# A change to a kernel

A Trainium2 kernel in raw Bass. Each change is traced through the code before it is run; then its result is given, and at the end why.

## The inputs

From the reference program:

~~~python
kernel_name = 'mk_adaln_d1_jaxref_r8_2b9e6b'
~~~

The reference program's inputs, by name, type and shape:

~~~text
L0_attn_x: float32 [16, 512, 128]
L0_attn_ln_g: float32 [128]
L0_attn_ln_b: float32 [128]
L0_attn_Wq: float32 [128, 1024]
L0_attn_Wk: float32 [128, 1024]
L0_attn_Wv: float32 [128, 1024]
L0_attn_Wo: float32 [1024, 128]
L0_ffn_w_gate: float32 [352, 128]
L0_ffn_w_up: float32 [352, 128]
L0_ffn_w_down: float32 [128, 352]
L0_c: float32 [16, 128]
L0_wmod: float32 [128, 768]
~~~

## The kernel

This version passes the check below. Parts that the changes do not touch are left out, as marked.

~~~python
from contextlib import ExitStack
from itertools import chain
import numpy as np
import concourse.bass as bass
from concourse import mybir
F32 = mybir.dt.float32
I32 = mybir.dt.int32
ALU = mybir.AluOpType
ACT = mybir.ActivationFunctionType
AX_X = mybir.AxisListType.X
P = 128
B = 16
NC = 4
D = 128
H = 16
HP = H // 2
DH = 64
R = 8
# ... lines 19 to 24 left out
FI = 352
# ... lines 26 to 31 left out
GB_N = 4
G = B // GB_N
T = GB_N * NC
HB = 32
# ... lines 36 to 43 left out
class Chain:
    def __init__(self, eng, sem):
        self.eng, self.sem, self.n, self.base = eng, sem, 0, 0
# ... lines 47 to 50 left out
    def wait(self, n=None):
        self.eng.wait_ge(self.sem, self.base + (self.n if n is None else n))
    def link(self, ins):
        self.inc(ins)
        self.wait()
def make_identity(nc, pool, ident, sem, count, value=1.0):
    nc.gpsimd.memset(ident, 0.0).then_inc(sem, 1)
    pool.wait_ge(sem, count + 1)
    nc.gpsimd.affine_select(out=ident, in_=ident, compare_op=ALU.not_equal, fill=value, base=0,
                            pattern=[[-1, ident.shape[1]]], channel_multiplier=1).then_inc(sem, 1)
# ... lines 61 to 65 left out
def token_stats(nc, ch, x, raw, mv, done, passed):
# ... lines 67 to 70 left out
        last = nc.vector.bn_aggr(mv[:, t], raw[:, t:t + 1])
    last.then_inc(done, 1)
def rsqrt_on_pool(nc, pool, rstd, var, nhalf, sem, n):
    nc.gpsimd.tensor_scalar(rstd, var, LN_EPS, None, ALU.add).then_inc(sem, 1)
# ... lines 75 to 80 left out
        at = 0
# ... lines 82 to 91 left out
        self.amax, self.scale, self.inv, self.raw, self.mv, self.rstd, self.nm = views
# ... lines 93 to 96 left out
        at = slice(n * GB_N, (n + 1) * GB_N)
        sp.dma_start(self.x[n % 2], s_x1[at].rearrange("b p c d -> p b c d")).then_inc(self.loaded[n % 2], 16)
    def load_md(self, sp, n, s_mod):
        at = slice(n * GB_N, (n + 1) * GB_N)
        sp.dma_start(self.md[n % 2], s_mod[at, SB:CB + 1, :].partition_broadcast(P)).then_inc(self.loaded[n % 2], 16)
    def pool(self, pool, n):
        pool.wait_ge(self.stat_ok, GB_N * (n + 1))
        rsqrt_on_pool(self.nc, pool, self.rstd, self.mv[:, :, :, 1], self.nhalf, self.pool_chain, n).then_inc(self.rstd_ok, 1)
    def vector(self, dve, ch, n, loads, src, passed):
        V, x, md = self.nc.vector, self.x[n % 2], self.md[n % 2]
# ... lines 107 to 118 left out
def front_pass(nc, x, ln_g, ln_b, c, wmod, s_mod, s_c, s_xnt, s_base):
    with ExitStack() as ctx:
        sb = lambda name, shape, dt=F32: ctx.enter_context(nc.sbuf_tensor("f_" + name, shape, dt))
        ps = lambda name, shape: ctx.enter_context(nc.psum_tensor("f_" + name, shape, F32))
        sem = lambda name: ctx.enter_context(nc.semaphore("f_" + name))
        S = 4
        ident = sb("ident", [P, P])
# ... lines 126 to 159 left out
        with nc.Block() as block:
# ... lines 161 to 213 left out
            def _(act):
# ... lines 215 to 220 left out
                def normalise(b, s, k):
                    act.wait_ge(nm_ok[k], b + 1)
                    src, dst = ((xs, hs), (hs, ns))[k]
# ... lines 224 to 246 left out
            def _(pe):
                pe.wait_ge(ident_ok, 2)
                pe.wait_ge(c_silu, 1)
                nc.tensor.transpose(p_ct[:], c_act[:], ident[0:B, 0:B]).then_inc(c_turned, 1)
# ... lines 251 to 273 left out
            def _(dve):
# ... lines 275 to 281 left out
                def neg_mean(b, s, k):
                    dve.wait_ge(rstd_ok[k], b + 1)
                    nc.vector.scalar_tensor_tensor(nm[k][:, s], mv[k][:, s, :, 0], -1.0, rstd[k][:, s],
                                                   ALU.mult, ALU.mult).then_inc(nm_ok[k], 1)
# ... lines 286 to 293 left out
                def make_xn(b, s, product):
                    dve.wait_ge(hat_ok[1], b + 1)
                    scaled = ch.inc(nc.vector.tensor_tensor(ns[s][:], ns[s][:], bcast(lng[:], 1, NC), ALU.mult))
                    ch.wait(product)
                    nc.vector.tensor_tensor(bs[s][:], bs[s][:], xs[s][:], ALU.add).then_inc(base_ok, 1)
                    ch.wait(scaled)
                    nc.vector.tensor_tensor(ns[s][:], ns[s][:], bcast(lnb[:], 1, NC), ALU.add).then_inc(xn_ok, 1)
# ... lines 301 to 324 left out
                nc.vector.tensor_scalar(mod[:, CB], mod[:, CB], 1.0, None, ALU.add).then_inc(mod_ready, 1)
# ... lines 326 to 329 left out
                first = ch.n
# ... lines 331 to 338 left out
def fp4_blocks(nc, ch, jobs):
    last = {}
    def each(instruction, first=False):
# ... lines 342 to 345 left out
    V = nc.vector
# ... lines 347 to 354 left out
    for k, (v, amax, scale, inv, step, done) in enumerate(jobs):
        ch.wait(last[k])
        V.tensor_tensor(v, v, bcast(scale, 2, QB), ALU.mult).then_inc(done, 1)
def fp4_weights(nc, ch, v, rows, nb, tmp):
    v3 = v[0:rows].rearrange("p (b k) -> p b k", k=QB)
    amax, scale, inv, mag, acc, t = (x[0:rows] for x in tmp)
    amax, scale, inv, err = amax[:, 0:nb], scale[:, 0:nb], inv[:, 0:nb], inv[:, 0:nb]
    mag, acc, t = (x[:, 0:nb * QB].rearrange("p (b k) -> p b k", k=QB) for x in (mag, acc, t))
    ch.link(nc.vector.tensor_reduce(amax, v3, op=ALU.max, axis=AX_X, apply_absolute_value=True))
# ... lines 364 to 379 left out
NQ = T * HP
RING = 8
class Units:
# ... lines 383 to 385 left out
    def fill(self, k=1, apart=False):
        at = [self.banks[(self.n + i) % RING] for i in range(k)]
        self.n += k
        if not (isinstance(self.base, int) and self.n <= RING):
            if apart:
# ... lines 391 to 395 left out
        bank = self.banks[self.n % RING]
# ... lines 397 to 401 left out
    def mark(self):
        return self.n
    def need(self, mark, apart=False):
        if apart:
            wait_apart(self.eng, self.emptied, self.base + mark, self.passed)
        else:
            self.eng.wait_ge(self.emptied, self.base + mark)
def main_pass(nc, Wq, Wk, Wv, Wo, w_gate, w_up, w_down, s_mod, s_c, s_xnt, s_base, s_x1, s_wgu, s_wdn, out):
    with ExitStack() as ctx:
        sb = lambda name, shape, dt=F32: ctx.enter_context(nc.sbuf_tensor("a_" + name, shape, dt))
        sem = lambda name: ctx.enter_context(nc.semaphore("a_" + name))
# ... lines 413 to 426 stand in the diff
        lead_blocks, schur_blocks = blocks[:, 0:3:2], blocks[:, 4:7:2]
        wkt, wvt, wqt = (blocks[:, i].rearrange("p (h m) -> p h m", m=P) for i in (1, 3, 5))
        recip, root, half = sb("recip", [P, 2, HB]), sb("root", [P, 2, HB]), sb("half", [P, 2, HB])
# ... lines 430 to 436 stand in the diff
        ffn_wd = w_rows[:, 2 * NW * D:2 * NW * D + FI]
        fp4_tmp = [w_tmp[:, FI * i:FI * i + FI] for i in range(3)]
        fp4_tmp = [w_tmp[:, 3 * FI + NBI * i:3 * FI + NBI * i + NBI] for i in range(3)] + fp4_tmp
        ya, yb = (sb(n, [P, NQ, R]) for n in ("ya", "yb"))
        basis = sb("basis", [P, R, 2, DH])
        norm, dinv, dots = sb("norm", [P, 2]), sb("dinv", [P, 2, R]), sb("dots", [P, R, 2])
# ... lines 443 to 449 stand in the diff
        filled, emptied, units_ok = sem("filled"), sem("emptied"), sem("units_ok")
        cg_in, cg_used = [sem(f"cg_in{i}") for i in range(2)], sem("cg_used")
        cc_in, cc_used = sem("cc_in"), sem("cc_used")
# ... lines 453 to 458 stand in the diff
        base_ok, y_out, x1_ok, saved = sem("base_ok"), sem("y_out"), sem("x1_ok"), sem("saved")
        ffn_w_in, ffn_w_ok, ffn_w_saved = sem("ffn_w_in"), sem("ffn_w_ok"), sem("ffn_w_saved")
        pool_chain, dve_chain, passed = sem("pool_chain"), sem("dve_chain"), sem("passed")
        def region(x, *shapes):
            flat = x.rearrange("p q c -> p (q c)") if len(x.shape) == 3 else x
# ... lines 464 to 476 left out
        hx = region(gram, (GB_N, NC, D), (GB_N, NC, D))
        hmd = [region(blocks[:, i], (GB_N, 2, D))[0] for i in (0, 2)]
        w_in, w_in_down, y0, hht_, x2 = region(kept, (2 * NW, D), (FI,), tokens, (NW, NC * P), tokens)
        hht = hht_.rearrange("p k (t m) -> p k t m", m=P)
        y1, ht = region(blocks[:, 4], tokens, tokens)
        x0, x1 = region(blocks[:, 6], tokens, tokens)
        sg, up, w_gu, gb0, gb1, gb2, ga3 = region(scaled[:], wide, wide, (2, FI), (1, D), (1, D), (1, D), (1, D))
        hh0, hh1, w_dn, q_amax, q_scale, q_inv, base1 = region(work[:], wide, wide, (NW, D), (NC * NBI,), (NC * NBI,), (NC * NBI,), tokens)
# ... lines 485 to 491 stand in the diff
        gram_free, kept_read, wk_read, nhalf_ok = sem("gram_free"), sem("kept_read"), sem("wk_read"), sem("nhalf_ok")
        rows_in, x_in = sem("rows_in"), [sem(f"x_in{i}") for i in range(3)]
        gate_ok, hh_ok, hhq_ok, y_in, done_ok = (sem(n) for n in ("gate_ok", "hh_ok", "hhq_ok", "y_in", "done_ok"))
        out_saved = [sem(f"out_saved{i}") for i in range(2)]
        last_in = sem("last_in")
        EARLY = (G - 1) * GB_N
        def rows(s, half):
# ... lines 499 to 504 stand in the diff
            def done(self, last):
                last.then_inc(filled, 1)
            def weights(self):
                self.pe.wait_ge(weights_in, 16 * 4)
                for w in (wk, wv, None):
                    for half in range(2):
                        bank = self.u.fill()
                        for i in range(4):
                            hp = 4 * half + i
                            src = xa[:, hp, :] if w is None else w[:, 2 * hp:2 * hp + 2, :].rearrange("p h d -> p (h d)")
                            last = nc.tensor.transpose(bank[:, i * P:(i + 1) * P], src, ident[:])
                        self.done(last)
            def gram_stage(self, g):
                def load_and_scale(tp):
# ... lines 519 to 521 left out
                    for i in range(2):
                        for half in range(2):
                            bank = self.u.fill()
                            last = nc.tensor.matmul(bank[:], cg[bb % 2][:, 2 * (tp % 2) + i], wk[:, 8 * half:8 * half + 8, :].rearrange("p h d -> p (h d)"),
                                                    start=True, stop=True)
                            self.done(last)
                    self.at["ck", tp] = self.u.mark()
                def project(tp):
                    self.u.need(self.at["ck", tp])
                    if tp % 2 == 1:
                        self.pe.sem_inc(cg_used, 1)
                    for half in range(2):
                        bank = self.u.fill()
                        for i in range(4):
                            for s in range(2):
                                h = 2 * (4 * half + i) + s
                                last = nc.tensor.matmul(bank[rows(s, None), i * P:(i + 1) * P].rearrange("p (t c) -> p t c", t=2), wk[:, h, :],
                                                        ck[tp % 2][:, :, h * DH:(h + 1) * DH], start=True, stop=True)
                        self.done(last)
                load_and_scale(0)
                yield
                for tp in range(T // 2):
                    if tp + 1 < T // 2:
                        load_and_scale(tp + 1)
                        yield
                    project(tp)
                    yield
                self.at["gram"] = self.u.mark()
            def grams_read(self):
# ... lines 551 to 557 stand in the diff
                self.pe.sem_inc(wk_read, 1)
            def turn_rows(self):
                self.pe.wait_ge(rows_in, 16 * (2 * NW + 1))
                for i in range(2):
                    bank = self.u.fill()
                    for k, (at, n) in enumerate(FI_CHUNKS):
                        last = nc.tensor.transpose(bank[:, at:at + n], w_in[0:n, NW * i + k], ident[0:n, 0:n])
                    self.done(last)
                bank = self.u.fill()
                for k, (at, n) in enumerate(FI_CHUNKS):
                    last = nc.tensor.transpose(bank[0:n, k * D:(k + 1) * D], w_in_down[:, at:at + n], ident[:])
                self.done(last)
                self.at["rows"] = self.u.mark()
                yield
            def gate_up(self, b):
                if b % GB_N == 0:
                    self.pe.wait_ge(hidden.ready, b // GB_N + 1)
                bank = self.u.fill()
                for t in range(NC):
                    last = nc.tensor.transpose(bank[:, t * P:(t + 1) * P], hx[b // GB_N % 2][:, b % GB_N, t], ident[:])
                self.done(last)
                m = self.u.mark()
                yield
                if b == 0:
                    self.u.need(self.at["rows"])
                self.u.need(m)
                for t in range(NC):
                    for i in range(2):
                        bank = self.u.fill()
                        last = nc.tensor.matmul(bank[:, 0:FI], ht[:, t], w_gu[:, i], start=True, stop=True)
                        self.done(last)
                    yield
            def down(self, b):
# ... lines 591 to 600 left out
                for t in range(NC):
                    for k, (at, n) in enumerate(FI_CHUNKS):
                        last = nc.tensor.matmul(bank[:, t * P:(t + 1) * P], hht[0:n, k, t], w_dn[0:n, k], start=(k == 0), stop=(k == NW - 1))
                self.done(last)
                yield
            def to_problems(self, src, mark):
                self.u.need(mark)
                for jb in range(HB // 4):
                    bank = self.u.fill()
                    for i in range(4):
                        last = nc.tensor.transpose(bank[:, i * P:(i + 1) * P], src[:, :, 4 * jb + i], ident[:])
                    self.done(last)
                    if jb % 2 == 1:
                        yield
            def from_problems(self, first):
                rows_ = blocks[:, first:first + 4].rearrange("p b (c r) -> p (b c) r", r=HB)
                for rb in range(HB // 4):
                    bank = self.u.fill()
                    for i in range(4):
                        last = nc.tensor.transpose(bank[:, i * P:(i + 1) * P], rows_[:, :, 4 * rb + i], ident[:])
                    self.done(last)
            def lead_extract(self, g):
                yield from self.to_problems(leads, self.at["gram"])
# ... lines 624 to 627 left out
            def scale_rows(self, k, stationary, moving):
                two = self.u.fill(2, apart=True)
                for i in range(8):
                    for c in range(4):
                        for s in range(2):
                            q = 32 * k + 8 * c + i
                            last = nc.tensor.matmul(two[s][HB * c:HB * c + HB, i * DH:(i + 1) * DH], stationary(s, q), moving(s, q),
# ... lines 635 to 654 stand in the diff
                def scale(k):
                    return self.scale_rows(k, lambda s, q: work[rows(s, 0), q, :],
                                           lambda s, q: beside(eyes[0][rows(s, 0)], gram[rows(s, 0), q, :]))
                marks = [scale(0)]
                for k in range(NQ // 32):
# ... lines 660 to 667 stand in the diff
                self.at["sback"] = self.u.mark()
            def assemble(self, g):
                self.u.need(self.at["sback"], apart=True)
                def scale(k):
                    return self.scale_rows(k, lambda s, q: work[rows(s, 1), q, :],
                                           lambda s, q: beside(kept[rows(s, 1), q, :], eyes[1][rows(s, 1)]))
                marks = [scale(0)]
                for k in range(NQ // 32):
# ... lines 676 to 682 stand in the diff
                for tb in range(T // 4):
                    bank = self.u.fill()
                    for i in range(4):
                        t = 4 * tb + i
                        last = nc.tensor.matmul(bank[:, i * P:(i + 1) * P], cc[:, t], src(t), start=True, stop=True)
                    self.done(last)
# ... lines 689 to 692 left out
            def down_to_heads(self, w, src, mark):
                self.u.need(mark)
                for half in range(2):
                    bank = self.u.fill()
                    for i in range(4):
                        for s in range(2):
                            h = 2 * (4 * half + i) + s
                            last = nc.tensor.matmul(bank[rows(s, None), i * P:(i + 1) * P].rearrange("p (t r) -> p t r", r=R), w[:, h, :],
                                                    src[:, :, h * R:(h + 1) * R], start=True, stop=True)
                    self.done(last)
# ... lines 703 to 705 left out
            def up_to_model(self, w, src, mark):
                self.u.need(mark)
                for k in range(2):
                    two = self.u.fill(2)
                    for b in range(2):
                        for i in range(4):
                            hp = 4 * k + i
                            last = nc.tensor.matmul(two[b][:, i * P:(i + 1) * P].rearrange("p (t r) -> p t r", r=R), w[rows(b, None), hp, :],
                                                    src[rows(b, None)].rearrange("p (t h) r -> p t h r", h=HP)[:, :, hp, :],
                                                    start=True, stop=True)
                        self.done(last)
# ... lines 717 to 725 stand in the diff
                            for s in range(2):
                                q = 32 * k + 8 * c + i
                                last = nc.tensor.matmul(two[s][32 * c:32 * c + R, i * DH:(i + 1) * DH], src[rows(s, None), q, :],
                                                        pair[rows(s, None), q, :], start=True, stop=True)
                    last.then_inc(filled, 2)
                    return self.u.mark()
                marks = [products(0)]
                yield
                for k in range(NQ // 32):
                    if k + 1 < NQ // 32:
                        marks.append(products(k + 1))
                        yield
                    self.u.need(marks[k])
                    for half in range(2):
                        bank = self.u.fill()
                        for i in range(4):
                            last = nc.tensor.transpose(bank[:, i * P:(i + 1) * P], via[:, 8 * (k % 2) + 4 * half + i], ident[:])
                        self.done(last)
                    mark = self.u.mark()
                    yield
                return mark
            def subspace(self, g):
# ... lines 748 to 754 stand in the diff
                m = yield from self.apply_inverse(ya, m, xa)
                self.u.need(m)
                yield from self.turn(lambda r: yb[:, :, r])
            def turn(self, src):
                for rb in range(R // 4):
                    bank = self.u.fill()
                    for i in range(4):
                        last = nc.tensor.transpose(bank[:, i * P:(i + 1) * P], src(4 * rb + i), ident[:])
                    self.done(last)
# ... lines 764 to 766 left out
            def output(self, g):
                self.pe.wait_ge(basis_out, g + 1)
                mz = yield from self.turn(lambda r: basis[:, r].rearrange("p s d -> p (s d)"))
                mp = yield from self.up_to_model(wqt, yb, mz)
                m = yield from self.apply_inverse(yb, mz, xb)
                m = yield from self.up_to_model(wkt, ya, m)
                m = yield from self.moments(lambda t: xa[:, t], m)
                self.u.need(m)
                self.pe.sem_inc(cc_used, 1)
                m = yield from self.down_to_heads(wv, xb, m)
                m = yield from self.up_to_model(wo, yb, m)
                for buf, mark in ((xc, mp), (xa, m)):
                    self.u.need(mark)
                    for tb in range(T // 4):
                        bank = self.u.fill()
                        for i in range(4):
                            last = nc.tensor.transpose(bank[:, i * P:(i + 1) * P], buf[:, 4 * tb + i], ident[:])
                        self.done(last)
# ... lines 785 to 787 left out
                for c in range(NC):
# ... lines 789 to 794 left out
                    for bb in range(GB_N):
                        t = NC * bb + c
                        last = nc.tensor.matmul(bank[:, bb * P:(bb + 1) * P], xc[:, t], xa[:, t], start=(c == 0), stop=True,
                                                skip_group_check=True)
# ... lines 799 to 811 left out
        class Scalar:
# ... lines 813 to 856 left out
            def move(self, out, view, scale=1.0):
                nc.scalar.activation(out, view, ACT.Copy, scale=scale).then_inc(emptied, 1)
            def flag(self, sem_):
                self.act.wait_ge(emptied, self.u.base + self.u.n)
                self.act.sem_inc(sem_, 1)
# ... lines 862 to 866 left out
            def gram_stage(self, g):
# ... lines 868 to 872 left out
                def g_units(tp):
                    for half in range(2):
# ... lines 875 to 878 left out
                        self.move(of(gram), columns[:, :, :, HB:DH])
                ck_units(0)
                yield
                for tp in range(T // 2):
                    if tp + 1 < T // 2:
# ... lines 884 to 887 left out
            def to_problems(self, block_, h, done):
                for jb in range(HB // 4):
                    bank = self.u.empty()
                    self.move(by_columns(block_)[:, :, 4 * jb:4 * jb + 4, :].rearrange("p s j i -> p j s i"),
                              bank[:].rearrange("p (j s h i) -> p j s h i", j=4, s=2, h=2)[:, :, :, h])
                    if jb == HB // 4 - 1:
                        self.flag(done)
                    if jb % 2 == 1:
                        yield
            def from_problems(self, dst):
                for jb in range(HB // 4):
                    bank = self.u.empty()
                    self.move(dst[:, :, 4 * jb:4 * jb + 4], bank[:].rearrange("p (j q) -> p q j", j=4))
            def lead_extract(self, g):
                yield from self.to_problems(lead_blocks, 0, lead_in)
            def lead_return(self, g):
                self.from_problems(work)
            def scale_rows(self, k):
                for s in range(2):
                    bank = self.u.empty()
                    at = (2 * k + s) * 8
                    self.move(scaled[:, at:at + 8], bank[:].rearrange("p (q c) -> p q c", c=DH))
# ... lines 910 to 929 stand in the diff
                    self.move(dst[:, 4 * tb:4 * tb + 4], bank[:].rearrange("p (t d) -> p t d", d=D))
                    if tb % 2 == 1:
                        yield
            def heads(self, dst):
                for half in range(2):
                    bank = self.u.empty()
                    self.move(dst[:].rearrange("p (t h) r -> p h t r", h=HP)[:, 4 * half:4 * half + 4], bank[:].rearrange("p (h t r) -> p h t r", h=4, r=R))
                yield
            def model(self, dst, scale=1.0):
                for k in range(2):
                    for b in range(2):
                        bank = self.u.empty()
                        self.move(dst[:].rearrange("p t (h s r) -> p s h t r", s=2, r=R)[:, b, 4 * k:4 * k + 4],
                                  bank[:].rearrange("p (h t r) -> p h t r", h=4, r=R), scale)
                    yield
            def inverse(self, dst, via):
                def products(k):
                    for s in range(2):
                        bank = self.u.empty()
                        self.move(via[:, 8 * (k % 2):8 * (k % 2) + 8, s * DH:(s + 1) * DH], bank[:].rearrange("p (i d) -> p i d", d=DH))
                products(0)
                yield
                for k in range(NQ // 32):
                    if k + 1 < NQ // 32:
                        products(k + 1)
                        yield
                    for half in range(2):
                        bank = self.u.empty()
                        self.move(dst[:, 32 * k:32 * k + 32].rearrange("p (c i) r -> p i c r", c=4)[:, 4 * half:4 * half + 4],
                                  bank[:].rearrange("p (i c z) -> p i c z", i=4, c=4)[:, :, :, 0:R])
                    yield
            def turned(self, dst):
                for rb in range(R // 4):
                    bank = self.u.empty()
                    self.move(dst[:, :, 4 * rb:4 * rb + 4], bank[:].rearrange("p (r q) -> p q r", r=4))
                yield
            def subspace(self, g):
                self.act.wait_ge(ffn_w_saved, 16 * (2 * NW + 1))
                yield from self.tiles(xa)
                yield from self.heads(ya)
                yield from self.inverse(yb, xb)
                yield from self.model(xa)
                yield from self.tiles(xb)
                yield from self.heads(ya)
                yield from self.inverse(yb, xa)
                for rb in range(R // 4):
                    bank = self.u.empty()
                    self.move(basis[:, 4 * rb:4 * rb + 4].rearrange("p r s d -> p r (s d)"), bank[:].rearrange("p (r c) -> p r c", r=4))
                self.flag(basis_in)
                yield
            def output(self, g):
                yield from self.turned(yb)
                self.act.wait_ge(saved, g * 16 * GB_N + 16 * GB_N)
                yield from self.model(xc, SCALE)
                yield from self.inverse(ya, xb)
                yield from self.model(xa)
                yield from self.tiles(xb)
                yield from self.heads(yb)
                yield from self.model(xa)
                yield from self.tiles(xc)
                yield from self.tiles(xa)
                for c in range(NC):
                    bank = self.u.empty()
                    self.move(xb[:].rearrange("p (b c) d -> p b c d", c=NC)[:, :, c], bank[:].rearrange("p (b d) -> p b d", d=D))
                    yield
                for bb in range(GB_N):
                    bank = self.u.empty()
                    self.move(xc[:, NC * bb:NC * bb + NC], bank[:].rearrange("p (c d) -> p c d", d=D))
                    self.flag(y_out)
# ... lines 999 to 1003 left out
        def straight(steps):
            for _ in steps:
                pass
        orders = {}
        def woven(e, *parts):
            done, order = [0] * len(parts), []
# ... lines 1010 to 1077 left out
        with nc.Block() as block:
            @block.sync
            def _(sp):
                sp.dma_start(wk[:], Wk.rearrange("k (h d) -> k h d", h=H)).then_inc(weights_in, 16)
                sp.dma_start(wv[:], Wv.rearrange("k (h d) -> k h d", h=H)).then_inc(weights_in, 16)
                sp.dma_start(xa[:, 0:HP, :], Wq.rearrange("k (h d) -> k h d", h=HP)).then_inc(weights_in, 16)
# ... lines 1084 to 1092 left out
                def tail(g):
                    for bb in range(GB_N):
                        b = g * GB_N + bb
                        sp.wait_ge(x1_ok, b + 1)
                        sp.dma_start(base_in[:], s_base[b]).then_inc(base_ok, 16)
                        sp.dma_start(ga[:], s_mod[b, GA:GA + 1, :].partition_broadcast(P)).then_inc(base_ok, 16)
# ... lines 1099 to 1101 left out
                def last_base(bb):
                    b = EARLY + bb
                    sp.dma_start(bases[bb], s_base[b]).then_inc(last_in, 16)
                    sp.dma_start(gas[bb], s_mod[b, GA:GA + 1, :].partition_broadcast(P)).then_inc(last_in, 16)
# ... lines 1106 to 1117 left out
                def store(g, bb):
                    sp.wait_ge(x1_ok, g * GB_N + bb + 2)
                    sp.dma_start(s_x1[g * GB_N + bb], xc[:, NC * bb:NC * bb + NC]).then_inc(saved, 16)
# ... lines 1121 to 1128 left out
                for i, (buf, at, n) in enumerate(ffn_w):
                    sp.dma_start(s_wgu[i // NW, at:at + n, :], buf[0:n]).then_inc(ffn_w_saved, 16)
                sp.dma_start(s_wdn, ffn_wd).then_inc(ffn_w_saved, 16)
# ... lines 1132 to 1141 left out
                sp.wait_ge(saved, 16 * GB_N * (G - 1))
# ... lines 1143 to 1148 left out
                for i, (buf, at, n) in enumerate(ffn_w):
                    sp.dma_start(w_in[0:n, i], s_wgu[i // NW, at:at + n, :]).then_inc(rows_in, 16)
                sp.dma_start(w_in_down, s_wdn).then_inc(rows_in, 16)
                sp.wait_ge(saved, 16 * GB_N * G)
# ... lines 1153 to 1156 left out
                for b in range(B):
# ... lines 1158 to 1160 left out
                    if b == 1:
                        sp.wait_ge(hidden.used, 1)
# ... lines 1163 to 1168 left out
                    if b == GB_N + 1:
                        sp.wait_ge(hidden.used, 2)
# ... lines 1171 to 1174 left out
            def _(pool):
                make_identity(nc, pool, ident[:], ident_ok, 0)
# ... lines 1177 to 1181 left out
                nc.gpsimd.memset(half[:], 0.5).then_inc(nhalf_ok, 1)
                pool.wait_ge(nhalf_ok, 2)
                def roots(n):
                    for i, (a, b) in enumerate(ROOTS):
                        pool.wait_ge(pivots_ok, n * 3 + (i - 2))
                        nc.gpsimd.tensor_tensor(root[:, :, a:b], recip[:, :, a:b], half[:, :, a:b], ALU.pow).then_inc(roots_ok, 1)
                def combine(g):
                    for bb in range(GB_N):
                        b, y = g * GB_N + bb, xc[:, NC * bb:NC * bb + NC]
                        pool.wait_ge(y_out, b + 1)
                        pool.wait_ge(base_ok, b * 32 + 32)
                        nc.gpsimd.tensor_tensor(y, y, ga[:].to_broadcast([P, NC, D]), ALU.mult).then_inc(pool_chain, 1)
                        pool.wait_ge(pool_chain, b + 1)
                        nc.gpsimd.tensor_tensor(y, y, base_in[:], ALU.add).then_inc(x1_ok, 1)
                def combine_last():
                    pool.wait_ge(last_in, 32 * GB_N)
                    for bb in range(GB_N):
                        b, y = EARLY + bb, xc[:, NC * bb:NC * bb + NC]
                        pool.wait_ge(y_out, b + 1)
                        nc.gpsimd.tensor_tensor(y, y, gas[bb].to_broadcast([P, NC, D]), ALU.mult).then_inc(pool_chain, 1)
                        pool.wait_ge(pool_chain, b + 1)
                        nc.gpsimd.tensor_tensor(y, y, bases[bb], ALU.add).then_inc(x1_ok, 1)
                def lengths(g):
# ... lines 1205 to 1219 stand in the diff
            @block.scalar
            def _(act):
                run(act, Scalar(act))
            @block.tensor
            def _(pe):
# ... lines 1225 to 1227 left out
            def _(dve):
# ... lines 1229 to 1235 left out
                def factor(block_, n, done):
                    m = by_columns(block_)
                    diagonal = block_[:, :, 0:HB * HB:HB + 1]
                    space = {"near": 0, "left": 2 * KEPT * HB, "right": 2 * KEPT * (HB + KEPT)}
                    def strip(j, which):
                        low = min(j // KEPT, 1) * KEPT
                        if j < KEPT:
                            i, c = {"near": ((j + 1, KEPT), (0, HB)), "left": ((KEPT, HB), (0, j)), "right": ((KEPT, HB), (KEPT, HB))}[which]
                        else:
                            i, c = {"near": ((j + 1, HB), (KEPT, HB)), "left": ((j + 1, HB), (0, KEPT)), "right": ((0, 0), (0, 0))}[which]
# ... lines 1246 to 1257 left out
                    def add(j, which, ready):
# ... lines 1259 to 1270 left out
                    inverse = pivot(0, settled)
                    for j in range(HB):
                        end = KEPT if j < KEPT else HB
                        ch.wait(inverse)
# ... lines 1275 to 1293 left out
                        if j + 1 < KEPT:
                            inverse = pivot(j + 1, settled)
                            add(j, "left", left)
                            add(j, "right", right)
                        elif j + 1 == KEPT:
                            settled = add(j, "right", right)
                            add(j, "left", left)
                            inverse = pivot(j + 1, settled)
                        elif j + 1 < HB:
                            settled = add(j, "near", near)
                            add(j, "left", left)
                            inverse = pivot(j + 1, settled)
                    ch.wait(inverse)
# ... lines 1307 to 1311 left out
                    V.tensor_tensor(m[:, :, KEPT:HB, KEPT:HB], m[:, :, KEPT:HB, KEPT:HB], bcast(root[:, :, KEPT:HB], 2, KEPT), ALU.mult).then_inc(done, 1)
# ... lines 1313 to 1318 left out
                def orthogonalise(g):
                    dve.wait_ge(basis_in, g + 1)
                    for k in range(R):
# ... lines 1322 to 1330 left out
                        if n:
                            rest = basis[:, k + 1:]
                            pr = prod[:, 0:n * 2 * DH].rearrange("p (n s d) -> p n s d", s=2, d=DH)
                            ch.link(V.tensor_tensor(wvec[:], u, bcast(dinv[:, :, k], 2, DH), ALU.mult))
                            ch.link(V.tensor_tensor(pr.rearrange("p n s d -> p n (s d)"), rest.rearrange("p n s d -> p n (s d)"),
                                                    bcast(wvec[:].rearrange("p s d -> p (s d)"), 1, n), ALU.mult))
                            ch.link(V.tensor_reduce(dots[:, 0:n], pr, op=ALU.add, axis=AX_X))
                            for s in range(2):
                                ch.inc(V.tensor_tensor(pr[:, :, s], bcast(dots[:, 0:n, s], 2, DH), bcast(u[:, s], 1, n), ALU.mult))
                            ch.wait()
                            ch.link(V.tensor_tensor(rest, rest, pr, ALU.subtract))
                    dve.wait_ge(lengths_ok, g * 2 + 2)
                    for s in range(2):
                        last = V.tensor_tensor(basis[:, :, s], basis[:, :, s], bcast(length[:, s], 2, DH), ALU.mult)
                    last.then_inc(basis_out, 1)
                def quantise(b):
                    dve.wait_ge(gate_ok, b + 1)
                    V.tensor_tensor(hh[b % 2], sg, up, ALU.mult).then_inc(hh_ok, 1)
                    dve.wait_ge(hh_ok, b + 1)
                    jobs = []
                    for half_ in range(2):
                        nb = NC * NBI // 2
                        amax, scale, inv = (x[:, half_ * nb:(half_ + 1) * nb] for x in (q_amax, q_scale, q_inv))
                        v = hh[b % 2][:, half_ * NC // 2:(half_ + 1) * NC // 2].rearrange("p t (b k) -> p (t b) k", k=QB)
                        step = outer_all[:, half_ * nb * QB:(half_ + 1) * nb * QB].rearrange("p (b k) -> p b k", k=QB)
                        jobs.append((v, amax, scale, inv, step, hhq_ok))
                    fp4_blocks(nc, ch, jobs)
                def finish(b):
                    i, y = b % 3, ys[b % 2]
                    x = xs[i] if b < EARLY else xc[:, NC * (b - EARLY):NC * (b - EARLY) + NC]
                    dve.wait_ge(y_in, b + 1)
                    early, late = len(range(i, min(b + 1, EARLY), 3)), len(range(i, b + 1, 3))
# ... lines 1363 to 1376 stand in the diff
                dve.wait_ge(ffn_w_in, 16 * (2 * NW + 1))
                for buf, at, n in ffn_w[:4]:
                    ch.link(fp4_weights(nc, ch, buf, n, NBF, fp4_tmp))
                lead(0)
                for buf, at, n in ffn_w[4:]:
# ... lines 1382 to 1384 left out
                first = ch.n
                with dve.Fori(0, G - 1) as g:
                    ch.base, ch.n = g * LINKS, first
# ... lines 1388 to 1390 left out
                    made = ch.n - first
                assert made == LINKS
                ch.base, ch.n = (G - 1) * LINKS, first
                schur(G - 1)
                for n in range(2):
                    hidden.vector(dve, ch, n, 2, hx[n], passed)
# ... lines 1397 to 1400 left out
                hidden.vector(dve, ch, 2, 4, hx[0], passed)
                orthogonalise(G - 1)
# ... lines 1403 to 1406 left out
                dve.wait_ge(hidden.used, 2)
# ... lines 1408 to 1436 left out
~~~

## The check

Each version is built for the chip and then run in the instruction-level simulator with its race detector on. The run must end, and the outputs must be finite and agree with the reference within bounds. A version can fail by a data race, a semaphore race, a deadlock, NaN or inf, wrong values, a read of memory that it has not written, or a refusal by the build. The simulator fills memory that was never written with NaN and refuses most reads of bytes that still belong to an earlier tile.

## Change 1, to the kernel above

~~~diff
--- before.py
+++ after.py
@@ -413,14 +413,14 @@
         ident, decay = sb("ident", [P, P]), sb("decay", [P, P])
         wk, wv = sb("wk", [P, H, DH]), sb("wv", [P, H, DH])
         wo = sb("wo", [P, HP, D])
-        solve = sb("solve", [P, 2 * NQ * HB + 2 * HB])
+        solve = sb("solve", [P, 3 * NQ * HB + 2 * HB])
         halves = solve[:, HB:HB + 2 * NQ * HB].rearrange("p (z q c) -> p z q c", z=2, c=HB)
         kept, gram = halves[:, 0], halves[:, 1]
         eyes = [solve[:, 0:HB], solve[:, HB + 2 * NQ * HB:2 * HB + 2 * NQ * HB]]
         work, pair = sb("work", [P, NQ, HB]), sb("pair", [P, NQ, DH])
         scaled = sb("scaled", [P, NQ // 2, DH])
         leads = scaled[:].rearrange("p q (z c) -> p (q z) c", z=2)
-        minus = [sb(f"minus{h}", [P, P]) for h in range(2)]
+        rest = solve[:, 2 * NQ * HB + 2 * HB:].rearrange("p (q c) -> p q c", c=HB)
         ck = [work[:, NQ // 2 * i:NQ // 2 * (i + 1), :].rearrange("p (t h) c -> p t (h c)", t=2) for i in range(2)]
         blocks = sb("blocks", [P, 7, HB * HB])
         by_columns = lambda x: x.rearrange("p b (c r) -> p b c r", r=HB)
@@ -430,7 +430,8 @@
         outer_all = sb("outer", [P, 4 * KEPT * HB])
         cg = [sb(f"cg{i}", [P, NC, D]) for i in range(2)]
         cc = sb("cc", [P, T, D])
-        xa, xb, xc = (sb(n, [P, T, D]) for n in ("xa", "xb", "xc"))
+        xa, xb = (rest[:, NQ // 2 * i:NQ // 2 * (i + 1)].rearrange("p q c -> p (q c)").rearrange("p (t d) -> p t d", d=D) for i in range(2))
+        xc = sb("xc", [P, T, D])
         NW = len(FI_CHUNKS)
         w_rows, w_tmp = xb[:].rearrange("p t d -> p (t d)"), xc[:].rearrange("p t d -> p (t d)")
         ffn_w = [(w_rows[:, D * i:D * i + D], *FI_CHUNKS[i % NW]) for i in range(2 * NW)]
@@ -443,7 +444,7 @@
         wvec, length = sb("wvec", [P, 2, DH]), sb("length", [P, 2, R])
         prod = outer_all
         xnt = [sb(f"xnt{i}", [P, NC, D]) for i in range(GB_N)]
-        base_in, ga = sb("base_in", [P, NC, D]), sb("ga", [P, 1, D])
+        base_in, ga, ga1, ga2 = sb("base_in", [P, NC, D]), sb("ga", [P, 1, D]), sb("ga1", [P, 1, D]), sb("ga2", [P, 1, D])
         nhalf = sb("nhalf", [P, GB_N, NC])
         banks = [ctx.enter_context(nc.psum_tensor(f"a_bank{i}", [P, BANK], F32)) for i in range(RING)]
         ident_ok, weights_in, consts_ok = sem("ident_ok"), sem("weights_in"), sem("consts_ok")
@@ -453,6 +454,7 @@
         lead_in, lead_out = sem("lead_in"), sem("lead_out")
         pivots_ok, roots_ok = sem("pivots_ok"), sem("roots_ok")
         schur_in, schur_out = sem("schur_in"), sem("schur_out")
+        squares_ok, complement_ok, sums_ok, inverse_ok = (sem(n) for n in ("squares_ok", "complement_ok", "sums_ok", "inverse_ok"))
         basis_in, basis_out = sem("basis_in"), sem("basis_out")
         xnt_in, xnt_used = [sem(f"xnt_in{i}") for i in range(GB_N)], sem("xnt_used")
         norms_ok, lengths_ok = sem("norms_ok"), sem("lengths_ok")
@@ -485,7 +487,7 @@
         base2, base3 = region(wk[:], tokens, tokens)
         hh, ys, xs, gb = [hh0, hh1], [y0, y1], [x0, x1, x2], [gb0, gb1, gb2]
         bases = [base_in[:], base1, base2, base3]
-        gas = [ga[:]] + [m[:].rearrange("p (u d) -> p u d", u=1) for m in minus] + [ga3]
+        gas = [ga[:], ga1[:], ga2[:], ga3]
         small = [c[:].rearrange("p c d -> p (c d)") for c in cg]
         small_at = lambda at, n: small[at // BANK][:, at % BANK:at % BANK + n]
         hidden = HiddenInput(nc, sem, hx, hmd, outer_all[:], small_at, nhalf[:])
@@ -499,6 +501,8 @@
             return slice(s * DH, s * DH + DH) if half is None else slice(s * DH + half * HB, s * DH + half * HB + HB)
         def beside(first, second):
             return bass.AP(first.tensor, first.offset, [first.ap[0], [second.offset - first.offset, 2], first.ap[1]])
+        def apart(first, second):
+            return bass.AP(first.tensor, first.offset, [first.ap[0], first.ap[1], [second.offset - first.offset, 2], first.ap[2]])
         class Tensor:
             def __init__(self, pe):
                 self.pe, self.u, self.at, self.order = pe, Units(pe, banks, filled, emptied, passed), {}, []
@@ -551,7 +555,7 @@
                 self.u.need(self.u.mark())
                 self.pe.sem_inc(gram_free, 1)
             def kept_free(self):
-                self.u.need(self.u.mark())
+                self.pe.wait_ge(inverse_ok, G * (NQ // 32))
                 self.pe.sem_inc(kept_read, 1)
             def wk_free(self):
                 self.u.need(self.u.mark())
@@ -635,20 +639,14 @@
                                                     start=True, stop=True)
                 last.then_inc(filled, 2)
                 return self.u.mark()
-            def squares(self, k, half, mask, known):
+            def squares(self, k):
                 four = self.u.fill(4, apart=True)
-                for c in range(4):
-                    at = 32 * k + 8 * c
-                    nc.tensor.matmul(four[c][:].rearrange("p (q z c) -> p q z c", z=2, c=HB)[:, :, half], mask[:], known[:, at:at + 8, :],
-                                     start=True, stop=False, skip_group_check=True)
                 for i in range(8):
                     for c in range(4):
                         for s in range(2):
                             both = scaled[HB * c:HB * c + HB, (2 * k + s) * 8 + i, :]
-                            last = nc.tensor.matmul(four[c][rows(s, None), i * DH:(i + 1) * DH], both, both, start=False, stop=True,
-                                                    skip_group_check=True)
+                            last = nc.tensor.matmul(four[c][rows(s, None), i * DH:(i + 1) * DH], both, both, start=True, stop=True)
                 last.then_inc(filled, 4)
-                return self.u.mark()
             def schur(self, g):
                 self.pe.wait_ge(units_ok, 1)
                 self.u.need(self.at["lead"], apart=True)
@@ -660,8 +658,9 @@
                     if k + 1 < NQ // 32:
                         marks.append(scale(k + 1))
                     self.u.need(marks[k], apart=True)
-                    m = self.squares(k, 1, minus[1], gram)
-                straight(self.to_problems(gram, m))
+                    self.squares(k)
+                self.pe.wait_ge(complement_ok, g * (NQ // 32) + NQ // 32)
+                straight(self.to_problems(gram, self.u.mark()))
             def schur_return(self, g):
                 self.pe.wait_ge(schur_out, g + 1)
                 self.from_problems(3)
@@ -676,7 +675,7 @@
                     if k + 1 < NQ // 32:
                         marks.append(scale(k + 1))
                     self.u.need(marks[k], apart=True)
-                    self.squares(k, 0, minus[0], kept)
+                    self.squares(k)
             def moments(self, src, mark):
                 if mark is not None:
                     self.u.need(mark)
@@ -717,9 +716,11 @@
                     mark = self.u.mark()
                     yield
                 return mark
-            def apply_inverse(self, src, mark, via):
+            def apply_inverse(self, src, mark, via, made=None):
                 self.u.need(mark, apart=True)
                 def products(k):
+                    if made is not None:
+                        self.pe.wait_ge(inverse_ok, made + k + 1)
                     two = self.u.fill(2, apart=True)
                     for i in range(8):
                         for c in range(4):
@@ -748,7 +749,7 @@
                 self.pe.wait_ge(cc_in, (g + 1) * 16 * GB_N)
                 m = yield from self.moments(lambda t: wv[:, :, 0:R], None)
                 m = yield from self.down_to_heads(wk, xa, m)
-                m = yield from self.apply_inverse(ya, m, xb)
+                m = yield from self.apply_inverse(ya, m, xb, g * (NQ // 32))
                 m = yield from self.up_to_model(wvt, yb, m)
                 m = yield from self.moments(lambda t: xa[:, t], m)
                 m = yield from self.down_to_heads(wk, xb, m)
@@ -910,20 +911,21 @@
             def squares(self, k, dst, scale=1.0):
                 for at in range(32 * k, 32 * k + 32, 8):
                     bank = self.u.empty()
-                    self.move(dst[:, at:at + 8], bank[:].rearrange("p (q z c) -> p q z c", z=2, c=HB), scale)
-            def solved(self, dst, scale=1.0):
+                    self.move(dst(at), bank[:].rearrange("p (q z c) -> p q z c", z=2, c=HB), scale)
+            def solved(self, dst, done, scale=1.0):
                 self.scale_rows(0)
                 for k in range(NQ // 32):
                     if k + 1 < NQ // 32:
                         self.scale_rows(k + 1)
                     self.squares(k, dst, scale)
+                    self.flag(done)
             def schur(self, g):
-                self.solved(halves.rearrange("p z q c -> p q z c"), -1.0)
+                self.solved(lambda at: apart(kept[:, at:at + 8], rest[:, at:at + 8]), squares_ok, -1.0)
                 straight(self.to_problems(schur_blocks, 1, schur_in))
             def schur_return(self, g):
                 self.from_problems(work)
             def assemble(self, g):
-                self.solved(pair[:].rearrange("p q (z c) -> p q z c", z=2))
+                self.solved(lambda at: pair[:, at:at + 8].rearrange("p q (z c) -> p q z c", z=2), sums_ok)
             def tiles(self, dst):
                 for tb in range(T // 4):
                     bank = self.u.empty()
@@ -1205,15 +1207,37 @@
                     for i, (a, b) in enumerate(LENGTHS):
                         pool.wait_ge(norms_ok, g * 2 + (i + 1))
                         nc.gpsimd.tensor_tensor(length[:, :, a:b], dinv[:, :, a:b], half[:, :, a:b], ALU.pow).then_inc(lengths_ok, 1)
-                roots(1)
-                roots(2)
-                with pool.Fori(0, G - 1) as g:
-                    roots(g * 2 + 3)
-                    lengths(g)
-                    roots(g * 2 + 4)
+                def complement(g):
+                    for k in range(NQ // 32):
+                        at = slice(32 * k, 32 * k + 32)
+                        pool.wait_ge(squares_ok, g * (NQ // 32) + k + 1)
+                        nc.gpsimd.tensor_tensor(gram[:, at], gram[:, at], rest[:, at], ALU.add).then_inc(complement_ok, 1)
+                def inverse(g):
+                    for k in range(NQ // 32):
+                        at = slice(32 * k, 32 * k + 32)
+                        pool.wait_ge(sums_ok, g * (NQ // 32) + k + 1)
+                        for s in range(2):
+                            corner = pair[rows(s, 0), at, 0:HB]
+                            last = nc.gpsimd.tensor_tensor(corner, corner, kept[rows(s, 0), at], ALU.subtract)
+                        last.then_inc(inverse_ok, 1)
+                def upto_schur(g):
+                    roots(g * 2 + 1)
+                    complement(g)
+                    if not isinstance(g, int) or g:
+                        lengths(g - 1)
+                    roots(g * 2 + 2)
+                upto_schur(0)
+                inverse(0)
+                with pool.Fori(0, G - 2) as g:
+                    upto_schur(g + 1)
+                    inverse(g + 1)
                     combine(g)
-                for n in range(G - 1):
-                    hidden.pool(pool, n)
+                upto_schur(G - 1)
+                hidden.pool(pool, 0)
+                inverse(G - 1)
+                hidden.pool(pool, 1)
+                combine(G - 2)
+                hidden.pool(pool, 2)
                 lengths(G - 1)
                 combine_last()
                 hidden.pool(pool, G - 1)
@@ -1363,14 +1387,10 @@
                     dve.wait_ge(x_in[i], 16 * (early + late))
                     ch.link(V.tensor_tensor(y, y, gb[i].to_broadcast([P, NC, D]), ALU.mult))
                     V.tensor_tensor(y, y, x, ALU.add).then_inc(done_ok, 1)
-                for tile in minus:
-                    last = V.memset(tile[:], 0.0)
-                ch.link(last)
                 dve.wait_ge(ident_ok, 2)
                 for s in range(2):
                     for h in range(2):
                         at = rows(s, h)
-                        V.tensor_scalar(minus[h][at, at], ident[at, at], -1.0, None, ALU.mult)
                         for eye in eyes:
                             last = V.tensor_copy(eye[at], ident[at, at])
                 last.then_inc(units_ok, 1)
~~~

### Trace

1. Hunks in order.
   - `solve` grows by NQ*HB; `rest` is its new tail; `minus` goes.
   - `xa`, `xb` become the two halves of `rest`; `xc` stays a tensor of its own.
   - `ga1`, `ga2` added and used in `gas`.
   - Four semaphores: `squares_ok`, `complement_ok`, `sums_ok`, `inverse_ok`.
   - Helper `apart` builds a 4-D access pattern.
   - `kept_free` waits on `inverse_ok`.
   - Tensor `squares` loses the mask matmul and uses `start=True`; `schur` waits on `complement_ok`; `assemble` and `apply_inverse` adapted (`made`).
   - Scalar `squares`/`solved` take a destination function and flag a semaphore.
   - Pool gains `complement` and `inverse` and is reordered.
   - Vector drops the `minus` set-up.

2. Space. T = 16, NQ = 128, HB = 32. `solve` grows by 4096 floats, 16384 B per partition. `xa` and `xb` gave up 2 × 2048 floats, 16384 B. `minus` frees 1024 B, and `ga1`, `ga2` take 1024 B. The net is zero.

3. Layout. Offsets in a `solve` row: eyes[0] 0–31, kept 32–4127, gram 4128–8223, eyes[1] 8224–8255, rest 8256–12351. `xa` is rest q 0–63 and `xb` is rest q 64–127, each 2048 floats seen as [16, 128]. No overlap with the eyes.

4. `apart(kept[:, at:at+8], rest[:, at:at+8])` gives [row,128], [32,8], [8224,2], [1,32]. At at = 120, z = 1 it ends at 12351, inside the row, and dim 0 steps one row. It matches the bank view "p q z c". Legal.

5. Does dropping the masks keep the arithmetic? Before, z = 1 became gram − squares on the h = 1 rows. Now rest = −squares and Pool adds it to gram. On the h = 0 rows gram differs from before, but `bank[:]...[:, :, :, :, h]` with h = 1 in `to_problems` takes only the h = 1 rows. kept still gets −squares. In `assemble`, the corner rows(s,0), z = 0 was squares − kept, which `ALU.subtract` reproduces. The values hold.

6. PSUM: each `squares` matmul covers rows(s), 64 partitions, with 64 columns of bank c, one matmul per region with `start=True`. Clearing a bank's bits, which the Trainium skill says `first_mm` does without touching data, harms nothing since nothing accumulates. Each row tile c has its own bank. All 512 columns × 128 partitions are written, so `rest` is fully defined before Pool reads it.

7. Semaphore counts. `flag(squares_ok)` fires four times per g, after `emptied` reaches the Scalar count. `complement` waits 4g+k+1, and Tensor waits `complement_ok` 4g+4. `sums_ok` and `inverse_ok` follow the same scheme: `made` = 4g, products(k) waits 4g+k+1, and `kept_free` waits 16. G = 4 agrees. Pool writing gram block k follows scale(k)'s read through filled, emptied and `squares_ok`. Closed.

8. Pool order: `complement(g + 1)` now precedes `lengths(g)`. This needs the Tensor schur(g+1) to precede output(g), which waits `basis_out`. The woven orders (lines 1010 to 1077) are left out, so this stays open. For the tail, g = 0, 1 run in the loop, then combine(G-2) follows `inverse(G-1)`; the SP waits on `saved` 192 and 256 fit groups 0, 1 and then 2 if `saved` starts at 64. No printed cycle.

9. `inverse` increments only on the s = 1 instruction. Each Q7 core takes instructions in order, and completion needs all eight cores, so cores 0 and 1 have done their s = 0 share. The corner and kept have equal start partitions. Closed.

10. Who else owns the bytes of `rest`? `xa` stages Wq: `sp.dma_start(xa[:, 0:HP, :], ...)`, read by `weights()`. But `xb` is also `w_rows = xb[:].rearrange(...)`: the FFN rows. `ffn_w` fills 2·NW·D = 768 floats and `ffn_wd` another 352, together 1120 floats, which is rest q 64 to 98. (NW = 3 from FI = 352 and 128-row chunks.)

11. When are those FFN bytes live? Vector: `for buf, at, n in ffn_w[:4]` quantises, then `lead(0)`, and only then `for buf, at, n in ffn_w[4:]`, in place in `xb`. After that SP stores them: `sp.dma_start(s_wgu[...], buf[0:n]).then_inc(ffn_w_saved, 16)` and `sp.dma_start(s_wdn, ffn_wd)`. Thus `xb` is live until `ffn_w_saved` reaches 16·7 = 112.

12. Who waited on that? Scalar `subspace`: `self.act.wait_ge(ffn_w_saved, 16 * (2 * NW + 1))`, ahead of its first `tiles(xa)`. That was the guard for the first writes to `xa` and `xb`. The change adds an earlier writer: Scalar `schur(0)` calls `solved(lambda at: apart(kept[...], rest[...]), squares_ok, -1.0)`, with no such wait.

13. Could something else order Scalar schur(0) after the stores? Its inputs come through Tensor: lead return of group 0, then scale and squares. The lead return follows Vector's `lead(0)`, whose signal comes before the `ffn_w[4:]` loop. Tensor schur waits `units_ok`, `at["lead"]` and bank marks; none follows the FFN work. `complement_ok` comes after the writes. The Vector schur(0), later than the FFN loop in program order, consumes `schur_in`, which Scalar flags only after these writes. `subspace(0)` needs the assembled inverse, so it cannot come before schur(0). A wait in an unseen Scalar line is not shown, and the printed guard in `subspace` would then be needless.

14. Trip by hand, g = 0. k = 0, 1: `rest` q 0–63, the `xa` half, harmless. k = 2: at = 64, 72, 80, 88 write q 64–95, FFN rows 0–5 and part of the down rows. k = 3, at = 96 covers the remaining down floats. Meanwhile Vector reads and writes rows 4 and 5 (q 80–87) and SP reads every row. Two engines, and a DMA, reach the same SBUF bytes with no semaphore between them. If the stores come later, the saved FFN weights are also wrong.

15. For g ≥ 1, `subspace(g-1)` has passed the guard, so only the first group is exposed. Pool's read of `rest` against `tiles(xa)` is ordered by Tensor's `complement_ok` wait.

16. Weighing: the unguarded write to `xb` in schur(0) follows from the printed lines on every schedule, as missing order does not depend on timing. The Pool order hang of step 8 is only possible and would come later, since `lengths(0)` waits behind group 1. Wrong FFN weights would be the consequence, but the unordered access itself is met first. A data race is forecast.

Verdict before the run: it fails with a data race (chance of passing: 7 in 100).

### Result

The version failed with a data race.

~~~text
RaceCondition: Single-core race (core 0)
WRITE(a_solve) without proper synchronization with prior op READ(a_solve) that updates a_ffn_w_saved to 16, but this WRITE only waited on a_ffn_w_saved >= 0. The prior op is SDMA packets on HWDGE queue of SP (qSPDynamicHW) engines 0,1,2,3,4,5,6,7,8,9,10,11,12,13,14,15 (#106 on engine 0).
Prior Instruction I-1059 :  SP DMACopy wait:S[a_ffn_w_ok]>=1 out=[dt.float32@s_wgu_set:[[128, 128], [1, 128]]] in=[dt.float32@a_solve_set+10304:[[12352, 128], [1, 128]]] queue=qSPDynamicHW mode=Copy oob_is_err=True cce_op=AluOpType.bypass single_packet=False ant_dge_precooked=True  update:S[a_ffn_w_saved]+=16
Current Instruction I-1821 : ACT Activation wait:S[a_filled]>=87 out=[dt.float32@a_solve_set+2080:[[12352, 128], [32, 8], [8224, 2], [1, 32]]] in=[dt.float32@a_bank6_set:[[512, 128], [1, 512]], 0, -1, 0] func=ActivationFunctionType.Copy  update:S[a_emptied]++1
~~~

## Trying a fix

Steps 10 to 14 found this: the DMA at offset 10304 reads `xb` (`rest` q 64, FFN row 0), and the activation at 2080 is `apart` with at = 64. Scalar `schur` needs the `ffn_w_saved` wait of 112, before `solved`.

~~~diff
--- before.py
+++ after.py
@@ -921,4 +921,5 @@
                     self.flag(done)
             def schur(self, g):
+                self.act.wait_ge(ffn_w_saved, 16 * (2 * NW + 1))
                 self.solved(lambda at: apart(kept[:, at:at + 8], rest[:, at:at + 8]), squares_ok, -1.0)
                 straight(self.to_problems(schur_blocks, 1, schur_in))
~~~

All seven stores complete at 112, and they follow Vector's in-place work, so the first write to `rest` is ordered after every FFN access. Vector's FFN loop needs nothing from Scalar `schur(0)`. The risk is a left-out SP wait ahead of the stores that depends on later Scalar work, or the Pool order of step 8, which the race may have hidden. Both are less likely than a pass. Chance of passing: 77 in 100.

The patched version failed with a data race.

~~~text
RaceCondition: Serialization hazard (Pool instruction with Q7 core 0 reading SBUF partitions 64-79 then Pool instruction with Q7 core 4 reading SBUF partitions 64-79): the earlier instruction is Pool instruction #96 and engine Pool is only synchronized with Pool instructions through #88 when the current instruction issues; two Q7 cores both reading, or both writing, the same 16 SBUF partitions at the same time can corrupt data and hang the Pool engine (seen on trn2 hardware). Make the Pool engine wait for the earlier instruction's completion before it issues the current one.
Earlier instruction:
I-1405 :  PL TensorTensor out=[dt.float32@a_pair_set+530432:[[8192, 32], [64, 32], [1, 32]]] in=[dt.float32@a_pair_set+530432:[[8192, 32], [64, 32], [1, 32]], dt.float32@a_solve_set+793632:[[12352, 32], [1, 1024]]] op=AluOpType.subtract  update:S[a_inverse_ok]++1
Current instruction:
[cut]
~~~

### A second try, on top of the first

The first race is gone and a second one that it hid now shows. I-1405, Pool #96, starts at `pair` partition 64 (530432 = 64·8192 + 6144, so s = 1, k = 3). Its Q7 core 0 reads 64-79. A later Pool instruction, cut from the message and likely a `roots` one, starts at partition 0, so core 4 reads 64-79. It waits on `pivots_ok`, while Pool is synchronized only through #88, ahead of the eight `inverse` instructions. The change's half-height corners set this off. Pool has to wait for all 4g+4 `inverse_ok` counts before leaving `inverse`. The mirror case stands in the tail: `hidden.pool(pool, 0)` ends with a likely full-height instruction, then the s = 1 instruction of `inverse(G - 1)` starts at 64, so `hidden.rstd_ok` needs a wait for 1.

~~~diff
--- before.py
+++ after.py
@@ -1222,4 +1222,5 @@
                             last = nc.gpsimd.tensor_tensor(corner, corner, kept[rows(s, 0), at], ALU.subtract)
                         last.then_inc(inverse_ok, 1)
+                    pool.wait_ge(inverse_ok, g * (NQ // 32) + NQ // 32)
                 def upto_schur(g):
                     roots(g * 2 + 1)
@@ -1236,4 +1237,5 @@
                 upto_schur(G - 1)
                 hidden.pool(pool, 0)
+                pool.wait_ge(hidden.rstd_ok, 1)
                 inverse(G - 1)
                 hidden.pool(pool, 1)
~~~

Both waits count only increments of Pool instructions already issued, so neither can deadlock, and later increments come after the waits. Other entries into `inverse` follow roots that Vector's work has consumed before `sums_ok`. The s = 0 corners keep each core on its own partitions. The remaining risks are the Pool order of step 8, another hazard behind this one, and whether `rstd_ok` covers the last instruction of the left-out lines. Chance of passing: 77 in 100.

The patched version passed the check.

The pass confirms that both faults are gone. It does not test the `hidden.rstd_ok` wait alone, which leans on the left-out lines of `rsqrt_on_pool`, nor was the patched version run on a chip. The patch cures the faults and gives up overlap: Scalar `schur(0)` holds back its k = 0 and 1 work too, which touches no weights. The old wait in `subspace` now looks redundant. The second try calls the corners half-height, which is wrong: `pair[rows(s, 0), at, 0:HB]` has 32 partitions, a quarter of the height, as the `[8192, 32]` of the message shows.

## Why change 1 failed

The rule for the first fault comes from the message: a write has to be ordered after a prior read of the same bytes, and here nothing ordered it after the stores that increment `ffn_w_saved`. In the passing kernel `xb` was a separate tensor that `schur` did not touch, and the wait at the head of `subspace` came before its first writes there.

The second fault has its own rule, given by the second message: two Q7 cores may not both read, or both write, the same 16 partitions at once. The cores are counted from the operand's start partition, so a 32-partition instruction that starts at 64 and a full-height one give partitions 64-95 to different cores. The later instruction is cut from the message, but its core 4 on partitions 64-79 puts its start at partition 0. Before the change TensorE's mask matmuls did this arithmetic, and the printed Pool instructions were full height.

A chip is exposed too: the Trainium skill's architecture page says engines are independent and unsynchronised access to the same memory is a real hazard. A late store would save overwritten weights (not run).

The trace in hindsight. The forecast of a data race was right, and steps 10 to 14 decided it. Step 5 misquotes an index: the printed line of `to_problems` ends in `[:, :, :, h]`, which picks the h axis. Step 13 is loose about `subspace(0)`: only its `apply_inverse` needs the assembled inverse, while the wait stands at its head, so the printed lines alone do not place that wait after `schur(0)`; the message's `a_ffn_w_saved >= 0` settles it.

Steps 8, 13 and 15 lean on left-out lines (woven orders, Vector's loop body), and step 10 infers NW = 3, which the length of `FI_CHUNKS` would confirm. The patched version keeps the Pool order of step 8 and ends, so that doubt closes in the simulator.

Step 9 holds for the shared increment, which the patched version keeps and passes with. Its "Closed" came too early, though. It compared the corner with `kept` inside one instruction and the s = 0 share with the s = 1 share, but not the s = 1 instruction with the next Pool instruction of full height. That was the second fault, and no step looked for it.

To carry over. When a buffer is turned into a view of another tensor, list every other alias of it and check that the waits protecting those aliases come before the new tensor's earliest writer, not just before the old one's. When Pool gains an instruction with another start partition, compare its cores with those of every Pool instruction, before or after it, that can still be in flight beside it.
